# A change to a kernel

A Trainium2 kernel in raw Bass. Each change is traced through the code before it is run; then its result is given, and at the end why.

## The inputs

The reference program's inputs, by name, type and shape:

~~~text
x: float32 [8, 256, 256]
ctx_1024: float32 [8, 256, 256]
L0_xattn_Wq: float32 [256, 256]
L0_xattn_bq: float32 [256]
L0_xattn_Wk: float32 [256, 256]
L0_xattn_bk: float32 [256]
L0_xattn_Wv: float32 [256, 256]
L0_xattn_bv: float32 [256]
L0_xattn_Wo: float32 [256, 256]
L0_xattn_bo: float32 [256]
L0_ffn_router_w1: float32 [256, 128]
L0_ffn_router_w2: float32 [128, 16]
L0_ffn_w1: float32 [16, 256, 512]
L0_ffn_w2: float32 [16, 256, 512]
L0_ffn_w3: float32 [16, 512, 256]
L1_xattn_Wq: float32 [1024, 256]
L1_xattn_bq: float32 [1024]
L1_xattn_Wk: float32 [1024, 256]
L1_xattn_bk: float32 [1024]
L1_xattn_Wv: float32 [1024, 256]
L1_xattn_bv: float32 [1024]
L1_xattn_Wo: float32 [256, 1024]
L1_ffn_router_w: float32 [8, 256]
L1_ffn_w1: float32 [256, 3072]
L1_ffn_w2: float32 [3072, 256]
L2_ffn_ln_gamma: float32 [256]
L2_ffn_ln_beta: float32 [256]
L2_ffn_fc1_q: int32 [256, 1024]
L2_ffn_fc1_scales: float32 [2, 1024]
L2_ffn_fc1_bias: float32 [1024]
L2_ffn_fc2_q: int32 [1024, 256]
L2_ffn_fc2_scales: float32 [8, 256]
L2_ffn_fc2_bias: float32 [256]
L3_xattn_in_proj_weight: float32 [768, 256]
L3_xattn_in_proj_bias: float32 [768]
L3_xattn_out_proj_weight: float32 [256, 256]
L3_xattn_out_proj_bias: float32 [256]
L3_ffn_weight: float32 [256, 256]
L3_ffn_bias: float32 [256]
~~~

## The kernel

This version passes the check below. Parts that the changes do not touch are left out, as marked.

~~~python
from contextlib import ExitStack
import concourse.bass as bass
from concourse import mybir
P = 128
F32 = mybir.dt.float32
F32R = mybir.dt.float32r
I32 = mybir.dt.int32
U32 = mybir.dt.uint32
ALU = mybir.AluOpType
ACT = mybir.ActivationFunctionType
AX = mybir.AxisListType
B, S, D = 8, 256, 256
# ... lines 13 to 24 left out
def norm_stats(nc, dve, src, sem, buf, tile0, n, count, at=0):
# ... lines 26 to 35 left out
def norm_rstd(nc, pool, chip, sem, buf, n, count, at=0):
    pool.wait_ge(sem["veps"], count + 1)
    nc.gpsimd.tensor_tensor(buf.rstd[:, at:at + n], buf.veps[:, at:at + n], chip.minus_half[:, 0:n], ALU.pow).then_inc(sem["rstd"], 1)
def norm_apply(nc, dve, src, sem, buf, tile0, n, count, out, sem_out, at=0):
# ... lines 40 to 65 left out
def head_attention(nc, chip, stage, w, prefetch):
    H, HD = 16, 64
    SCALE = HD ** -0.5
    E = H * HD
    NCH = E // P
    HPC = P // HD
# ... lines 72 to 91 left out
    def rows(h):
        return (slice(0, HD), slice(HD, P)) if h % 2 == 0 else (slice(HD, P), slice(0, HD))
# ... lines 94 to 100 left out
    with ExitStack() as ctx:
# ... lines 102 to 126 left out
        sem = stage_semaphores(nc, chip, stage,
                   "stats aggr veps rstd hn zeros proj0 proj1 out ctx ctx_hi ctx_lo hT_hi hT_lo k_hi k_lo "
                   "q_hi q_lo vb score nmax prob rinv probn T probT pv oT oT_lo Wo_hi Wo_lo xadd wload x x_rest "
# ... lines 130 to 135 left out
        def placed(f, what, i):
            return sem[f"{what}_placed{i}"], 16 * COPIES[what] * (f + 1)
# ... lines 138 to 148 left out
        def _(sp):
# ... lines 150 to 159 left out
            def place(f, what, i):
                sp.wait_ge(sem[what + "_lo"], f * NCH + (i + 1) * CPR)
                hi, lo = fresh[what]
                for half in range(2):
                    own, other = rows(half)
                    heads = slice(2 * CPR * i + half, 2 * CPR * (i + 1), 2)
                    copies = [(k_hi, own, hi), (k_hi, other, hi), (k_lo, own, lo)] if what == "k" else [(q2, own, hi), (q2, other, lo)]
                    for to, at, part in copies:
                        sp.dma_start(to[at, heads, :].bitcast(F32), part[own, :, :].bitcast(F32)).then_inc(placed(f, what, i)[0], 16)
            def places(b, more, part=None):
                for s in range(NU):
                    for name, f in rounds_at(s, b, more, delay=1):
                        if name != "hT" and name[0] != "v":
                            place(f, *name)
                    if s == LAG + 2 and part is not None:
                        prefetch.part(sp, sem["wload"], part)
# ... lines 176 to 178 left out
            for what in "kq":
                place(0, what, 0)
# ... lines 181 to 190 left out
        def _(pe):
# ... lines 192 to 201 left out
            def front(f, name):
# ... lines 203 to 216 left out
                elif name[0] == "v":
                    half, j = divmod(name[1], TB)
                    passes = [(c, wt, kc) for c, wt in ((ctx_hi, W_hi), (ctx_hi, W_lo), (ctx_lo, W_hi)) for kc in range(KC)]
                    for n, (c, wt, kc) in enumerate(passes):
                        last = nc.tensor.matmul(ps[:, :], c[:, kc, j * P:(j + 1) * P], wt[:, kc, half * BANK:(half + 1) * BANK],
                                                start=(n == 0), stop=(n == len(passes) - 1))
                else:
                    hi, lo = (ctx_hi, ctx_lo) if name[0] == "k" else (hT_hi, hT_lo)
                    passes = [(wt, x, kc) for wt, x in ((W_hi, hi), (W_hi, lo), (W_lo, hi)) for kc in range(KC)]
                    for o in range(CPR):
                        c = name[1] * CPR + o
                        for n, (wt, x, kc) in enumerate(passes):
# ... lines 229 to 231 left out
            def scores(b, u):
                c, hh, qt = unit(u)
                if qt == 0 and c % CPR == 0:
                    pe.wait_ge(*placed(b, "k", c // CPR))
                    pe.wait_ge(*placed(b, "q", c // CPR))
# ... lines 237 to 248 left out
                last.then_inc(sem["T"], 1)
            def weighted_values(b, c):
# ... lines 251 to 254 left out
                for kc in range(KC):
                    for i in range(2):
                        at = (2 * c + i) * HD
                        last = nc.tensor.matmul(ps_o[c % 2][i * HD:(i + 1) * HD, :], vb[:, kc, at:at + HD], probT[:, c % 2, kc, i, :],
                                                start=(kc == 0), stop=(kc == KC - 1))
                last.then_inc(sem["pv"], 1)
            def output(b):
# ... lines 262 to 267 left out
                for qt in range(TB):
                    for c in range(NCH):
                        passes = (oT_hi[:, c, qt, :], w.Wo_hi), (oT_hi[:, c, qt, :], w.Wo_lo), (oT_lo(c)[:, qt, :], w.Wo_hi)
                        for n, (o, wt) in enumerate(passes):
# ... lines 272 to 389 left out
        def _(act):
# ... lines 391 to 398 left out
            def high_part(what, f, c):
                act.wait_ge(*projected(f, (what, c // CPR)))
                k, o = rounds.index((what, c // CPR)) % NPB, c % CPR
                if o == 0:
                    if c > 0:
                        act.wait_ge(*placed(f, what, c // CPR - 1))
                    elif not first(f):
                        act.wait_ge(*placed(f - 1, what, NKQ - 1))
# ... lines 407 to 412 left out
                    for c in range(name[1] * CPR, (name[1] + 1) * CPR):
                        high_part(name[0], f, c)
            def exponentials(b, u):
                act.wait_ge(sem["nmax"], b * NU + u + 1)
                for i in range(2):
                    last = nc.scalar.activation(prob[:, u % NPROB, i, :], ps_score[u % NB][:, i, :], ACT.Exp,
                                                bias=nmax[:, u % NPROB, i:i + 1], accum_out=rsum[:, u % NPROB, i:i + 1])
                last.then_inc(sem["prob"], 1)
            def keep_probT(b, u):
                c, hh, qt = unit(u)
                act.wait_ge(sem["T"], b * NU + u + 1)
                if qt == 0:
                    after(act, sem["pv"], b * NCH + c - 1)
                nc.scalar.copy(probT[:, c % 2, :, :, qt * P:(qt + 1) * P], ps_T[u % 2][:, :, :, :]).then_inc(sem["probT"], 1)
            def keep_output(b, c):
                act.wait_ge(sem["pv"], b * NCH + c + 1)
                nc.scalar.activation(oT_hi[:, c, :, :], ps_o[c % 2][:, :].rearrange("p (q s) -> p q s", q=TB), ACT.Identity,
                                     bias=w.bv[:, c:c + 1]).then_inc(sem["oT"], 1)
            def batch(b, more):
                for s in range(NU):
                    for name, f in rounds_at(s, b, more, delay=1):
                        read_round(f, name)
                    if s >= LAG:
                        keep_probT(b, s - LAG)
                    elif not first(b):
                        keep_probT(b - 1, NU + s - LAG)
                    exponentials(b, s)
                    if s > LAG and (s - LAG) % TB == 0:
                        keep_output(b, (s - LAG) // TB - 1)
                    elif s <= LAG and (NU + s - LAG) % TB == 0 and not first(b):
                        keep_output(b - 1, (NU + s - LAG) // TB - 1)
                    if more and s == CTX_STEP:
                        context_high(b + 1)
            for h in range(2):
                own, other = rows(h)
                finite = chip.ident[other, :].unsqueeze(1).unsqueeze(1).to_broadcast([HD, NCH, KC, P])
                last = nc.scalar.activation(k_lo[other, :, :].rearrange("p (c h) (a b) -> p c h a b", h=2, b=P)[:, :, h, :, :], finite, ACT.Copy, scale=0.0)
            last.then_inc(sem["zeros"], 1)
            context_high(0)
            for name in early:
                read_round(0, name)
            batch(0, True)
            with act.Fori(1, B - 1) as b:
                batch(b, True)
            batch(B - 1, False)
            for u in range(NU - LAG, NU + 1):
                if u < NU:
                    keep_probT(B - 1, u)
                if u % TB == 0:
                    keep_output(B - 1, u // TB - 1)
        @block.gpsimd
        def _(pool):
            chip.sems.clear_last_stage(nc)
            norm_rstd(nc, pool, chip, sem, nb, TB, 0)
            nc.gpsimd.tensor_copy(w.Wo_hi, w.WoT).then_inc(sem["Wo_hi"], 1)
            norm_rstd(nc, pool, chip, sem, nb, TB, 1)
            pool.wait_ge(sem["Wo_hi"], 1)
            nc.gpsimd.tensor_tensor(w.Wo_lo, w.WoT, w.Wo_hi.bitcast(F32), ALU.subtract).then_inc(sem["Wo_lo"], 1)
            with pool.Fori(2, B) as f:
                norm_rstd(nc, pool, chip, sem, nb, TB, f)
def narrow_head_attention(nc, chip, stage, w, prefetch, late=(), x_rest=(), linear=None, out=None, start=()):
    H, HD = 16, 16
    SCALE = HD ** -0.5
    E = H * HD
    NCH = E // P
    NPAIR = H // 2
    NT = B * NPAIR
    PPU = 4
    NUNIT = NT // PPU
    UPB = NPAIR // PPU
    PPG = 2
    NG = NT // PPG
    GPB = NPAIR // PPG
    RING = 4
    NPT = 4
    NO = 4
    NV = 3
    NPROJ = 3
    LAG = 7
    HALF = 64
# ... lines 493 to 498 stand in the diff
        EVENTS += [(8 * f - 10, 0, "hT", f), (8 * f - 8, 0, "q", f), (8 * f - 6 if f != 0 else -12, 0, "k", f),
                   (8 * f - 2, 1, "v", f), (8 * f + 20, 3, "out", f)]
    for u in range(NUNIT):
        EVENTS += [(4 * u + 4, 2, "mT", u), (4 * u + LAG + 6, 2, "OT", u), (4 * u + LAG + 8, 2, "BT", u)]
    BLOCK, TOP, TINY = 32, 7.5, 1e-30
    NBLK = TB * D // BLOCK
    ROUND = 1.5 * 2.0 ** 23
    EXPONENT = 0x7F800000
    ITEMS = range(B + 1) if linear else ()
    def item_step(i, k=0):
        return 8 * (i - 1) + 22 + k + (2 if i == B - 1 and k >= 3 else 0)
    for i in ITEMS:
        EVENTS.append((item_step(i) + 13, 4, "XT", i))
        if i > 0:
            EVENTS.append((item_step(i) + 17, 4, "lin", i - 1))
    EVENTS.sort()
    LAST = EVENTS[-1][0] + 1
    BANK_OF = {(kind, n): i % NPROJ for i, (s, o, kind, n) in enumerate(EVENTS)}
    BEFORE = {(kind, n): EVENTS[i - NPROJ][2:] if i >= NPROJ else None for i, (s, o, kind, n) in enumerate(EVENTS)}
    def rounds_at(s):
        return [(kind, n) for at, o, kind, n in EVENTS if at == s]
    def group_at(s):
        n, odd = divmod(s - LAG - PPG, PPG)
        return n if not odd and 0 <= n < NG else None
    with ExitStack() as ctx:
        def sb(name, shape, dt=F32):
            return ctx.enter_context(nc.sbuf_tensor(f"{stage}_{name}", shape, dt))
        def pb(name, shape):
            return ctx.enter_context(nc.psum_tensor(f"{stage}_{name}", shape, F32))
        nb = norm_buffers(nc, ctx, stage, TB)
        hn = sb("hn", [P, TB, D])
        hT_hi, hT_lo = sb("hT_hi", [P, KC, S], F32R), sb("hT_lo", [P, KC, S], F32R)
        ctxT = sb("ctxT", [P, KC, S])
        ctx_hi, ctx_lo = sb("ctx_hi", [P, KC, S], F32R), sb("ctx_lo", [P, KC, S], F32R)
        W_hi = [sb(f"W{kind}_hi", [P, KC, E], F32R) for kind in "qkv"]
        weights = {kind: (W, hi, lo) for kind, W, hi, lo in zip("qkv", (w.WqT, w.WkT, w.WvT), W_hi, (w.Wq_lo, w.Wk_lo, w.Wv_lo))}
        k_hi, k_lo, q_hi, q_lo = (sb(n, [P, NCH, S], F32R) for n in ("k_hi", "k_lo", "q_hi", "q_lo"))
        qa, ka = (sb(n, [P, RING, PPU, S], F32R) for n in ("qa", "ka"))
        vb = sb("vb", [P, NV, TB, H, STRIP])
        row_of_ones = sb("row_of_ones", [K2 - K1, S], F32R)
        probT = sb("probT", [P, NPT, 2, KC, S])
        osb = sb("osb", [P, NO, S])
        on = sb("on", [P, 2, TB, P])
        oT = sb("oT", [P, NCH, TB, P])
        nmax = sb("nmax", [P, 2, TB, 2 * PPU])
        m_hi, m_lo = (sb(n, [2 * PPU, 2, S], F32R) for n in ("m_hi", "m_lo"))
        rinv = sb("rinv", [P, 2, 2 * TB * PPU])
        if linear:
            lb = norm_buffers(nc, ctx, stage + "_l", TB)
            amax, qscale, iscale = (sb(n, [P, NBLK]) for n in ("amax", "qscale", "iscale"))
            l_hn, v, grid, low, t_, up, rows_, WT, xT = (linear.work[:, n, :, :] for n in range(9))
        ps_s = [pb(f"s{i}", [P, TB, S]) for i in range(2)]
        ps_t = [pb(f"t{i}", [P, KC, S]) for i in range(2)]
        ps_o = pb("o", [P, S])
        ps_proj = [pb(f"proj{i}", [P, BANK]) for i in range(NPROJ)]
        sem = stage_semaphores(nc, chip, stage,
                               "stats aggr veps rstd hn ones bq W_hi W_lo ctx ctx_hi ctx_lo xbias wload late x_next x_rest "
                               "row_of_ones ka_ones x_first ident k_raw q_raw v_raw consts hTp qp kp vp mTp OTp BTp outp hT_hi hT_lo q_hi q_lo k_hi k_lo vb m_hi m_lo rinv on oT xadd "
                               "score nmax st exp pv osb qrow0 qrow1 qrow2 qrow3 krow0 krow1 krow2 krow3 mrow0 mrow1"
                               + (" l_stats l_aggr l_veps l_rstd l_hn amax qscale iscale v grid unit low big t_ up upp step rows_ "
                                  "XTp linp kept l_xbias l_xadd stored" if linear else ""))
        l_sem = {name: sem["l_" + name] for name in "stats aggr veps rstd hn".split()} if linear else None
        projected = {"hT": "hTp", "q": "qp", "k": "kp", "v": "vp", "mT": "mTp", "OT": "OTp", "BT": "BTp", "out": "outp", "XT": "XTp", "lin": "linp"}
        consumed = {"hT": "hT_lo", "q": "q_lo", "k": "k_lo", "v": "vb", "mT": "m_lo", "OT": "on", "BT": "oT", "out": "xadd", "XT": "kept", "lin": "l_xadd"}
        ROWS = 2 * 3 * 16
        def placed(kind, u):
            return sem[f"{kind}row{u % RING}"], ROWS * (u // RING + 1)
        def three(a_hi, a_lo, b_hi, b_lo):
            return [(a, b, kc) for a, b in ((a_hi, b_hi), (a_hi, b_lo), (a_lo, b_hi)) for kc in range(KC)]
        def bank(kind, n):
            return ps_proj[BANK_OF[kind, n]]
        block = ctx.enter_context(nc.Block())
        @block.sync
        def _(sp):
            def context(f):
# ... lines 574 to 585 stand in the diff
            def place_unit(u):
                if u >= RING:
                    sp.wait_ge(sem["st"], 2 * PPU * (u - RING + 1))
                place("q", u)
                place("k", u)
            context(0)
            for name, dst, src in start:
                sp.dma_start(dst, src).then_inc(sem[name], 16)
            sp.wait_ge(sem["row_of_ones"], 1)
            for i in range(2):
                sp.dma_start(ka[i * HALF + K1:i * HALF + K2, :, :, :].rearrange("r g p s -> r (g p) s").bitcast(F32),
# ... lines 597 to 604 stand in the diff
                if u % UPB == 0 and u // UPB + 1 < B:
                    context(u // UPB + 1)
            if linear:
                for n in range(B):
                    sp.wait_ge(sem["l_xadd"], n + 1)
                    for j in range(n * TB, (n + 1) * TB):
                        sp.dma_start(out[j * P:(j + 1) * P, :], chip.x[:, j, :]).then_inc(sem["stored"], 16)
                sp.wait_ge(sem["stored"], 16 * TILES)
        @block.tensor
        def _(pe):
            def project(kind, n):
                if BEFORE[kind, n] is not None:
                    was, m = BEFORE[kind, n]
                    pe.wait_ge(sem[consumed[was]], m + 1)
                ps = bank(kind, n)
                if kind == "hT":
                    if n == 0 and start:
                        pe.wait_ge(sem["ident"], 16)
                    pe.wait_ge(sem["hn"], n + 1)
                    for j in range(TB):
                        for kc in range(KC):
                            last = nc.tensor.transpose(ps[:, kc * S + j * P:kc * S + (j + 1) * P], hn[:, j, kc * P:(kc + 1) * P], chip.ident[:, :])
                elif kind in "qkv":
                    if n == 0:
                        pe.wait_ge(sem["W_lo"], "kqv".index(kind) + 1)
                    _, hi, lo = weights[kind]
                    if kind == "q":
                        pe.wait_ge(sem["hT_lo"], n + 1)
                    else:
                        pe.wait_ge(sem["ctx_lo"], n + 1)
                    h_hi, h_lo = (hT_hi, hT_lo) if kind == "q" else (ctx_hi, ctx_lo)
                    for o in range(2):
                        if kind == "v":
                            passes = [(h[:, kc, o * P:(o + 1) * P], W[:, kc, :]) for h, W, kc in three(h_hi, h_lo, hi, lo)]
                        else:
                            passes = [(W[:, kc, o * P:(o + 1) * P], h[:, kc, :]) for W, h, kc in three(hi, lo, h_hi, h_lo)]
                        for i, (lhsT, rhs) in enumerate(passes):
                            last = nc.tensor.matmul(ps[:, o * S:(o + 1) * S], lhsT, rhs, start=(i == 0), stop=(i == len(passes) - 1))
                elif kind == "mT":
                    pe.wait_ge(sem["nmax"], 2 * PPU * (n + 1))
                    for qt in range(TB):
                        last = nc.tensor.transpose(ps[0:2 * PPU, qt * P:(qt + 1) * P], nmax[:, n % 2, qt, :], chip.ident[:, :])
                elif kind == "OT":
                    pe.wait_ge(sem["osb"], 2 * (n + 1))
                    for qt in range(TB):
                        for g in range(2):
                            at = (qt * 2 + g) * P
                            last = nc.tensor.transpose(ps[:, at:at + P], osb[:, (2 * n + g) % NO, qt * P:(qt + 1) * P], chip.ident[:, :])
                elif kind == "BT":
                    pe.wait_ge(sem["on"], n + 1)
                    for qt in range(TB):
                        last = nc.tensor.transpose(ps[:, qt * P:(qt + 1) * P], on[:, n % 2, qt, :], chip.ident[:, :])
                elif kind == "XT":
                    pe.wait_ge(sem["rows_"], n + 1)
                    for kc in range(KC):
                        for j in range(TB):
                            last = nc.tensor.transpose(ps[:, kc * S + j * P:kc * S + (j + 1) * P], rows_[:, j, kc * P:(kc + 1) * P], chip.ident[:, :])
                elif kind == "lin":
                    pe.wait_ge(sem["kept"], n + 2)
                    for j in range(TB):
                        for kc in range(KC):
                            last = nc.tensor.matmul(ps[:, j * D:(j + 1) * D], xT[:, kc, j * P:(j + 1) * P], WT[:, kc, :], start=(kc == 0), stop=(kc == KC - 1))
                else:
                    if n == 0 and late:
                        pe.wait_ge(sem["late"], 16 * len(late))
                    pe.wait_ge(sem["oT"], NCH * (n + 1))
                    for qt in range(TB):
                        for c in range(NCH):
                            last = nc.tensor.matmul(ps[:, qt * D:(qt + 1) * D], oT[:, c, qt, :], w.WoT[:, c, :], start=(c == 0), stop=(c == NCH - 1))
                last.then_inc(sem[projected[kind]], 1)
            def scores_and_shifted(T, t, i):
                o = 1 - i
                now, behind = 0 <= T < NT, 0 <= t < NT
                if now:
                    u, j = divmod(T, PPU)
                    if i == 0 and j == 0:
                        pe.wait_ge(*placed("q", u))
                        pe.wait_ge(*placed("k", u))
                    if T > 0:
                        pe.wait_ge(sem["nmax"], 2 * (T - 1) + i + 1)
# ... lines 685 to 692 left out
                for half in range(2):
                    if now:
                        rows = slice(i * HALF, i * HALF + K1)
                        last_s = nc.tensor.matmul(ps_s[i][:, half, :], qa[rows, u % RING, j, half * P:(half + 1) * P], ka[rows, u % RING, j, :],
                                                  start=True, stop=True)
                    if behind:
                        rows = slice(o * HALF, o * HALF + K2)
                        last_t = nc.tensor.matmul(ps_t[o][:, half, :], ka[rows, v % RING, m, half * P:(half + 1) * P], qa[rows, v % RING, m, :],
# ... lines 701 to 725 left out
        def _(dve):
# ... lines 727 to 738 left out
            def low_part(kind, f):
                lo, hi, bias = (k_lo, k_hi, w.bk) if kind == "k" else (q_lo, q_hi, w.bq)
# ... lines 741 to 744 left out
                for c in range(NCH):
                    if f > 0:
                        dve.wait_ge(*placed(kind, UPB * (f - 1) + c))
# ... lines 748 to 753 left out
            def normalise(u):
                dve.wait_ge(sem["OTp"], u + 1)
                heads = bank("OT", u)[:, :].rearrange("p (n s) -> p n s", s=STRIP)
                nc.vector.reciprocal(rinv[:, u % 2, :], heads[:, :, HD]).then_inc(sem["rinv"], 1)
                after(dve, sem["BTp"], u - 1)
                dve.wait_ge(sem["rinv"], u + 1)
                nc.vector.tensor_tensor(on[:, u % 2, :, :].rearrange("p q (h d) -> p (q h) d", d=HD), heads[:, :, 0:HD],
                                        rinv[:, u % 2, :].unsqueeze(2).to_broadcast([P, 2 * TB * PPU, HD]), ALU.mult).then_inc(sem["on"], 1)
# ... lines 762 to 769 left out
                    dve.wait_ge(sem["xbias"], b + 1)
                dve.wait_ge(sem["outp"], b + 1)
                xt = chip.x[:, b * TB:(b + 1) * TB, :]
                nc.vector.tensor_tensor(xt, xt, bank("out", b)[:, :].rearrange("p (j d) -> p j d", j=TB), ALU.add).then_inc(sem["xadd"], 1)
            def read_round(kind, n):
                if kind == "hT":
                    hT_low(n)
                elif kind in "qk":
                    low_part(kind, n)
                elif kind == "mT":
                    maxima_low(n)
                elif kind == "OT":
                    normalise(n)
                elif kind == "out":
                    add(n)
                elif kind == "lin":
                    linear_add(n)
            def linear_add(n):
                dve.wait_ge(sem["l_xbias"], n + 1)
                dve.wait_ge(sem["linp"], n + 1)
                xt = chip.x[:, n * TB:(n + 1) * TB, :]
                nc.vector.tensor_tensor(xt, xt, bank("lin", n)[:, :].rearrange("p (j d) -> p j d", j=TB), ALU.add).then_inc(sem["l_xadd"], 1)
            def quantise(i, k):
                src = (linear.W if i == 0 else l_hn[:, :, :]).rearrange("p j (n k) -> p j n k", k=BLOCK)
                blocks = lambda ap: ap.rearrange("p (j n) -> p j n", j=TB)
                if k == 0 and i > 0:
                    dve.wait_ge(sem["xadd"], i)
                    norm_stats(nc, dve, chip.x, l_sem, lb, (i - 1) * TB, TB, i - 1)
                elif k == 2 and i == B:
                    dve.wait_ge(sem["v"], i)
                    norm_apply(nc, dve, chip.x, l_sem, lb, (i - 1) * TB, TB, i - 1, l_hn, sem["l_hn"])
                elif k == 3:
                    if i == 0:
                        dve.wait_ge(sem["wload"], 32)
                    else:
                        dve.wait_ge(sem["l_hn"], i)
                    nc.vector.tensor_reduce(blocks(amax[:, :]), src, AX.X, ALU.max, apply_absolute_value=True).then_inc(sem["amax"], 1)
                    dve.wait_ge(sem["amax"], i + 1)
                    after(dve, sem["rows_"], i)
                    nc.vector.tensor_scalar(qscale[:, :], amax[:, :], 1.0 / TOP, TINY, ALU.mult, ALU.max).then_inc(sem["qscale"], 1)
                elif k == 4:
                    dve.wait_ge(sem["qscale"], i + 1)
                    nc.vector.reciprocal(iscale[:, :], qscale[:, :]).then_inc(sem["iscale"], 1)
                    dve.wait_ge(sem["iscale"], i + 1)
                    nc.vector.tensor_tensor(v[:, :, :].rearrange("p j (n k) -> p j n k", k=BLOCK), src,
                                            blocks(iscale[:, :]).unsqueeze(3).to_broadcast([P, TB, NBLK // TB, BLOCK]), ALU.mult).then_inc(sem["v"], 1)
                elif k == 5:
                    dve.wait_ge(sem["v"], i + 1)
                    after(dve, sem["upp"], i)
                    nc.vector.tensor_scalar(grid[:, :, :].bitcast(U32), v[:, :, :].bitcast(U32), EXPONENT, None, ALU.bitwise_and).then_inc(sem["grid"], 1)
                    dve.wait_ge(sem["grid"], i + 1)
                    nc.vector.tensor_scalar(grid[:, :, :], grid[:, :, :], 1.0, 1.0 / 8, ALU.max, ALU.mult).then_inc(sem["unit"], 1)
                elif k == 6:
                    dve.wait_ge(sem["unit"], i + 1)
                    nc.vector.scalar_tensor_tensor(low[:, :, :], grid[:, :, :], -0.5, v[:, :, :], ALU.mult, ALU.add).then_inc(sem["low"], 1)
                    dve.wait_ge(sem["low"], i + 1)
                    nc.vector.scalar_tensor_tensor(t_[:, :, :], grid[:, :, :], ROUND, low[:, :, :], ALU.mult, ALU.add).then_inc(sem["big"], 1)
                elif k == 7:
                    dve.wait_ge(sem["big"], i + 1)
                    nc.vector.scalar_tensor_tensor(t_[:, :, :], grid[:, :, :], -ROUND, t_[:, :, :], ALU.mult, ALU.add).then_inc(sem["t_"], 1)
                    dve.wait_ge(sem["t_"], i + 1)
                    nc.vector.tensor_tensor(up[:, :, :], t_[:, :, :], low[:, :, :], ALU.is_lt).then_inc(sem["up"], 1)
                elif k == 8 and i == B:
                    dve.wait_ge(sem["up"], i + 1)
                    nc.vector.tensor_tensor(up[:, :, :], up[:, :, :], grid[:, :, :], ALU.mult).then_inc(sem["upp"], 1)
                    dve.wait_ge(sem["upp"], i + 1)
                    nc.vector.tensor_tensor(t_[:, :, :], t_[:, :, :], up[:, :, :], ALU.add).then_inc(sem["step"], 1)
                    dve.wait_ge(sem["step"], i + 1)
                    dve.wait_ge(sem["XTp"], i)
                    nc.vector.tensor_tensor(rows_[:, :, :].rearrange("p j (n k) -> p j n k", k=BLOCK), t_[:, :, :].rearrange("p j (n k) -> p j n k", k=BLOCK),
                                            blocks(qscale[:, :]).unsqueeze(3).to_broadcast([P, TB, NBLK // TB, BLOCK]), ALU.mult).then_inc(sem["rows_"], 1)
            for T in range(FIRST, LAST + 1):
                if 0 <= T < NT:
                    largest(T, 0)
                for this in rounds_at(T - 1):
                    read_round(*this)
                if 0 <= T < NT:
                    largest(T, 1)
                for i in ITEMS:
                    for k in range(9):
# ... lines 850 to 856 stand in the diff
                            dve.wait_ge(sem["x_next"], 16)
# ... lines 858 to 864 stand in the diff
                    weights_low("k")
                if T == APPLY:
                    weights_low("q")
                    weights_low("v")
        @block.scalar
        def _(act):
            def weights_high(kind):
                W, hi, lo = weights[kind]
                if start:
                    act.wait_ge(sem[kind + "_raw"], 16 if kind == "v" else 32)
                if kind == "q":
                    nc.scalar.activation(hi[:, :, :], W, ACT.Copy, scale=SCALE).then_inc(sem["W_hi"], 1)
                else:
                    nc.scalar.copy(hi[:, :, :], W).then_inc(sem["W_hi"], 1)
            def context_high(f):
                act.wait_ge(sem["ctx"], 16 * KC * (f + 1))
                after(act, sem["vp"], f)
                nc.scalar.copy(ctx_hi[:, :, :], ctxT[:, :, :]).then_inc(sem["ctx_hi"], 1)
            def hT_high(f):
                act.wait_ge(sem["hTp"], f + 1)
                after(act, sem["qp"], f)
                nc.scalar.copy(hT_hi[:, :, :], bank("hT", f)[:, :].rearrange("p (k s) -> p k s", k=KC)).then_inc(sem["hT_hi"], 1)
            def high_part(kind, f):
                hi, bias = (k_hi, w.bk) if kind == "k" else (q_hi, w.bq)
                act.wait_ge(sem[kind + "p"], f + 1)
                if kind == "q" and f == 0:
                    act.wait_ge(sem["bq"], 1)
                ps = bank(kind, f)
                for c in range(NCH):
                    if f > 0:
                        act.wait_ge(*placed(kind, UPB * (f - 1) + c))
                    last = nc.scalar.activation(hi[:, c, :], ps[:, c * S:(c + 1) * S], ACT.Identity, bias=bias[:, c:c + 1])
                last.then_inc(sem[kind + "_hi"], 1)
            def keep_v(f):
                if f == 0:
                    act.wait_ge(sem["ones"], 1)
                act.wait_ge(sem["vp"], f + 1)
                after(act, sem["pv"], GPB * (f - NV + 1))
                nc.scalar.copy(vb[:, f % NV, :, :, 0:HD], bank("v", f)[:, :].rearrange("p (j h d) -> p j h d", j=TB, d=HD)).then_inc(sem["vb"], 1)
            def maxima_high(u):
                act.wait_ge(sem["mTp"], u + 1)
                if u >= 2:
                    act.wait_ge(sem[f"mrow{u % 2}"], 64 * (u // 2))
                nc.scalar.copy(m_hi[:, u % 2, :], bank("mT", u)[0:2 * PPU, 0:S]).then_inc(sem["m_hi"], 1)
            def place_maxima(u, t):
                part, name = (m_hi, "m_hi") if t == 0 else (m_lo, "m_lo")
                act.wait_ge(sem[name], u + 1)
                if t == 0 and u >= RING:
                    act.wait_ge(sem["st"], 2 * PPU * (u - RING + 1))
                for i in range(2):
                    row = i * HALF + K1 + t
                    act.dma_start(qa[row:row + 1, u % RING, :, :].bitcast(F32),
                                  part[i * PPU:(i + 1) * PPU, u % 2, :].bitcast(F32)).then_inc(sem[f"mrow{u % 2}"], 16)
            def keep_oT(u):
                b, c = divmod(u, UPB)
                if u == 0 and late:
                    act.wait_ge(sem["late"], 16 * len(late))
                act.wait_ge(sem["BTp"], u + 1)
                after(act, sem["outp"], b)
                nc.scalar.activation(oT[:, c, :, :], bank("BT", u)[:, 0:S].rearrange("p (q s) -> p q s", q=TB), ACT.Identity,
                                     bias=w.bv[:, c:c + 1]).then_inc(sem["oT"], 1)
            def keep_output(n):
                act.wait_ge(sem["pv"], n + 1)
                after(act, sem["OTp"], (n - NO) // 2 + 1)
                nc.scalar.copy(osb[:, n % NO, :], ps_o[:, :]).then_inc(sem["osb"], 1)
            def exponentials(t, i):
                act.wait_ge(sem["st"], 2 * t + (1 - i) + 1)
                after(act, sem["pv"], (t - NPT) // PPG + 1)
                nc.scalar.activation(probT[:, t % NPT, i, :, :], ps_t[i][:, :, :], ACT.Exp).then_inc(sem["exp"], 1)
            def read_round(kind, n):
                if kind == "hT":
                    hT_high(n)
                elif kind in "qk":
                    high_part(kind, n)
                elif kind == "v":
                    keep_v(n)
                elif kind == "mT":
                    maxima_high(n)
                elif kind == "BT":
                    keep_oT(n)
                elif kind == "XT":
                    keep_rows(n)
            def keep_rows(i):
                act.wait_ge(sem["XTp"], i + 1)
                after(act, sem["linp"], i - 1)
                nc.scalar.copy((WT if i == 0 else xT)[:, :, :], bank("XT", i)[:, :].rearrange("p (k s) -> p k s", k=KC)).then_inc(sem["kept"], 1)
            for T in range(FIRST, LAST + 1):
                t = T - LAG
                if T == STATS:
                    weights_high("k")
                if T == APPLY:
                    weights_high("q")
                    weights_high("v")
                    for dst, src in x_rest[:1]:
                        act.dma_start(dst, src).then_inc(sem["x_next"], 16)
                    for dst, src in late:
                        act.dma_start(dst, src).then_inc(sem["late"], 16)
                    for dst, src in x_rest[1:]:
# ... lines 963 to 968 stand in the diff
                if 0 <= t < NT:
                    exponentials(t, 1)
                for kind, n in rounds_at(T - 1):
                    if kind == "mT":
                        place_maxima(n, 0)
                if group_at(T - 1) is not None:
                    keep_output(group_at(T - 1))
                if 0 <= t < NT:
                    exponentials(t, 0)
                for kind, n in rounds_at(T - 1):
                    if kind == "mT":
                        place_maxima(n, 1)
                if T == (STATS if linear else NPAIR):
                    loads = prefetch(act, sem["wload"])
            act.wait_ge(sem["wload"], 16 * loads)
        @block.gpsimd
        def _(pool):
            chip.sems.clear_last_stage(nc)
            nc.gpsimd.memset(row_of_ones[:, :].bitcast(F32), 1.0).then_inc(sem["row_of_ones"], 1)
            if start:
                nc.gpsimd.memset(chip.minus_half[:, :], -0.5).then_inc(sem["consts"], 1)
                nc.gpsimd.memset(vb[:, :, :, :, :], 1.0).then_inc(sem["ones"], 1)
                pool.wait_ge(sem["consts"], 1)
            def output_bias(b):
                if w.bo is not None:
                    if b == 0 and late:
                        pool.wait_ge(sem["late"], 16 * len(late))
                    pool.wait_ge(sem["hn"], b + 1)
                    for j in range(TB):
                        last = nc.gpsimd.tensor_tensor(chip.x[:, b * TB + j, :], chip.x[:, b * TB + j, :], w.bo, ALU.add)
                    last.then_inc(sem["xbias"], 1)
            def context_low(f):
                pool.wait_ge(sem["ctx_hi"], f + 1)
                nc.gpsimd.tensor_tensor(ctx_lo[:, :, :], ctxT[:, :, :], ctx_hi[:, :, :].bitcast(F32), ALU.subtract).then_inc(sem["ctx_lo"], 1)
            def linear_norm(n):
                norm_rstd(nc, pool, chip, l_sem, lb, TB, n)
                if n == B - 1:
                    return
                pool.wait_ge(sem["l_rstd"], n + 1)
                after(pool, sem["v"], n + 1)
                for j in range(TB):
                    last = nc.gpsimd.tensor_scalar(l_hn[:, j, :], chip.x[:, n * TB + j, :], lb.mv[:, j, 0:1], lb.rstd[:, j:j + 1], ALU.subtract, ALU.mult)
                last.then_inc(sem["l_hn"], 1)
            def linear_bias(n):
                pool.wait_ge(sem["l_hn"], n + 1)
                xt = chip.x[:, n * TB:(n + 1) * TB, :]
                nc.gpsimd.tensor_tensor(xt, xt, linear.bias.unsqueeze(1).to_broadcast([P, TB, D]), ALU.add).then_inc(sem["l_xbias"], 1)
            def scale_rows(i):
                pool.wait_ge(sem["up"], i + 1)
                nc.gpsimd.tensor_tensor(up[:, :, :], up[:, :, :], grid[:, :, :], ALU.mult).then_inc(sem["upp"], 1)
                pool.wait_ge(sem["upp"], i + 1)
                nc.gpsimd.tensor_tensor(t_[:, :, :], t_[:, :, :], up[:, :, :], ALU.add).then_inc(sem["step"], 1)
                pool.wait_ge(sem["step"], i + 1)
                after(pool, sem["XTp"], i)
                for j in range(TB):
                    last = nc.gpsimd.tensor_tensor(rows_[:, j, :].rearrange("p (n k) -> p n k", k=BLOCK), t_[:, j, :].rearrange("p (n k) -> p n k", k=BLOCK),
                                                   qscale[:, j * NBLK // TB:(j + 1) * NBLK // TB].unsqueeze(2).to_broadcast([P, NBLK // TB, BLOCK]), ALU.mult)
                last.then_inc(sem["rows_"], 1)
            for T in range(FIRST, LAST + 1):
                for f in range(B):
                    if T == 8 * f + STATS:
                        norm_rstd(nc, pool, chip, sem, nb, TB, f)
                    if T == (8 * f + CTX if f != 0 else FIRST):
                        context_low(f)
                    if T == 8 * f + 4:
                        output_bias(f)
                if T == FIRST and not start:
                    nc.gpsimd.memset(vb[:, :, :, :, :], 1.0).then_inc(sem["ones"], 1)
                for i in ITEMS:
                    if i > 0 and T == item_step(i):
                        linear_norm(i - 1)
                    if i > 0 and T == item_step(i) + 4:
                        linear_bias(i - 1)
                    if i < B and T == item_step(i, 8):
                        scale_rows(i)
def expert_choice_ffn(nc, chip, stage, w, prefetch, heads):
    E, CAP, FF = 16, 64, 512
    RH = 128
    NF = FF // P
    SLOTS = B * CAP // P
# ... lines 1049 to 1052 left out
    with ExitStack() as ctx:
# ... lines 1054 to 1066 left out
        place = sb("place", [P, CAP], U32)
# ... lines 1068 to 1088 left out
        sem = stage_semaphores(nc, chip, stage,
                   "stats aggr veps rstd hn hTp hT hidden routerT logit top next nmax exp slotp slot "
                   "saved heads_hi heads_lo rows_due gathered0 gathered1 rowsTp rowsT up gate y y_hi y_lo rowsT_lo W_hi W_lo down weighted added wload raw")
# ... lines 1092 to 1117 left out
        def _(pe):
# ... lines 1119 to 1150 left out
            def up(e, q):
                pe.wait_ge(sem["W_lo"], 3 * (e + 1))
                pe.wait_ge(sem["rowsT_lo"], (e + 1) * KC)
                for f in range(NF):
                    after(pe, sem["y"], e * NF + f - 1)
                    for n, ps in enumerate((ps_gate, ps_value)):
                        for kc in range(KC):
                            for i, (W, h) in enumerate(three(matrix(W_hi[q], n), matrix(W_lo[q], n), rowsT_hi, rowsT_lo)):
# ... lines 1159 to 1161 left out
            def down(e, q):
                def product(s, fs):
                    for f in fs:
                        if s == 0 or f == NF - 1:
                            pe.wait_ge(sem["y_lo"], e * NF + f + 1)
                        for i, (h, W) in enumerate(three(y_hi, y_lo, matrix(W_hi[q], 2), matrix(W_lo[q], 2))):
# ... lines 1168 to 1202 left out
        def _(dve):
            def choose():
# ... lines 1205 to 1214 left out
                for i in range(CAP // TOP):
                    these = slice(i * TOP, (i + 1) * TOP)
                    then(nc.vector.max(best[:, these], prob[:, :]))
                    then(nc.vector.max_index(place[:, these], best[:, these], prob[:, :]))
# ... lines 1219 to 1223 left out
                for twice in range(2):
                    nc.vector.tensor_scalar(slots[:, 0, twice, :], best[:, :], rinv[:, :], None, ALU.mult)
                    last = nc.vector.tensor_copy(slots[:, 1, twice, :], place[:, :])
# ... lines 1227 to 1229 left out
                for i, out in enumerate((weight, token)):
# ... lines 1231 to 1267 left out
            def heads_low():
                for n, what in enumerate("kqv"):
# ... lines 1270 to 1408 left out
def context_attention(nc, chip, stage, prefetch, w, q):
    with ExitStack() as ctx:
# ... lines 1411 to 1428 left out
        sem = stage_semaphores(nc, chip, stage, "stats aggr veps rstd hn hTp hT score nmax prob T probT rinv out xadd ctxT ctxr wload raw taken")
        block = ctx.enter_context(nc.Block())
        @block.sync
        def _(sp):
# ... lines 1433 to 1438 left out
            for k, done in enumerate(chip.scattered):
# ... lines 1440 to 1474 left out
                last.then_inc(sem["T"], 1)
# ... lines 1476 to 1551 left out
        def _(act):
# ... lines 1553 to 1558 left out
                after(act, sem["T"], b)
# ... lines 1560 to 1565 left out
                act.wait_ge(sem["T"], b + 1)
                nc.scalar.copy(probT[:, :, :, :], ps_T[:, :, :, :]).then_inc(sem["probT"], 1)
            for k, done in enumerate(chip.scattered):
# ... lines 1569 to 1614 left out
    q.sem = semaphores(stage, "stats aggr veps rstd hn hTp hT hT_hi hT_lo dequant W_hi W_lo half_b2 up y y_hi y_lo down hb xres xadd wload")
    sa, sem = q.sa, q.sem
# ... lines 1617 to 1656 left out
def quantised_ffn(nc, chip, stage, w, prefetch, q):
    F = 1024
    NF = F // P
    with ExitStack() as ctx:
# ... lines 1661 to 1664 left out
        na, h, hT_hi, hT_lo, sa, sem = q.na, q.h, q.hT_hi, q.hT_lo, q.sa, q.sem
# ... lines 1666 to 1682 left out
        def _(pe):
            def up(g):
                pe.wait_ge(sem["hT_lo"], (g + 1) * KC)
                for f in range(NF):
                    after(pe, sem["y"], g * NF + f - 1)
                    for kc in range(KC):
                        for i, (Wp, h) in enumerate(three(W_hi[0], W_lo[0], hT_hi, hT_lo)):
# ... lines 1690 to 1692 left out
            def down(g):
                for t in range(GT):
                    if t % 2 == 0:
                        after(pe, sem["xadd"], g * 2 + t // 2 - 1)
                    for f in range(NF):
                        if t == 0:
                            pe.wait_ge(sem["y_lo"], g * NF + f + 1)
                        for i, (h, Wp) in enumerate(three(y_hi, y_lo, W_hi[1], W_lo[1])):
# ... lines 1701 to 1773 left out
def top2_experts(nc, chip, stage, w, prefetch):
# ... lines 1775 to 1778 left out
    NCH = sum(WIDTHS) // P
# ... lines 1780 to 1786 left out
    with ExitStack() as ctx:
# ... lines 1788 to 1842 left out
        sem = stage_semaphores(nc, chip, stage,
                   "consts late cleared stats aggr veps rstd hn saved hTp hT routed score top both rank W_hi W_lo_pool W_lo_dve col pair rows table "
                   "gathered0 gathered1 gathered2 gathered3 gathered4 gathered5 hT_last scoreT scorep rowsTp rowsT rowsT_lo up relu sq yTp y_hi y_lo down z")
# ... lines 1846 to 1863 left out
        def _(sp):
            sp.dma_start(route[:, :], chip.route_dram).then_inc(sem["consts"], 16)
            for part in prefetch.late_parts:
                prefetch.part(sp, sem["late"], part)
# ... lines 1868 to 1875 left out
        def _(pe):
# ... lines 1877 to 1913 left out
            def up(t, at):
                pe.wait_ge(sem["rowsT_lo"], t + 1)
                after(pe, sem["relu"], t - 1)
                for kc in range(KC):
                    for i, (h, W) in enumerate(three(rowsT_hi, rowsT_lo, W1_hi, W1_lo)):
# ... lines 1919 to 1927 left out
            def down(t, at):
                pe.wait_ge(sem["y_lo"], t + 1)
                after(pe, sem["z"], t - 1)
                for f in range(NFT):
                    for i, (h, W) in enumerate(three(y_hi, y_lo, W2_hi, W2_lo)):
# ... lines 1933 to 1959 left out
        def _(dve):
# ... lines 1961 to 1992 left out
            def choose(place):
                countdown = w.countdown.unsqueeze(1).to_broadcast([P, TILES, E])
                source = (score, rest)[place]
                then(nc.vector.tensor_reduce(best[:, place, :], source[:, :, :], AX.X, ALU.max))
                then(nc.vector.tensor_tensor(key[:, :, :], source[:, :, :], spread(best[:, place, :]), ALU.is_equal))
                then(nc.vector.tensor_tensor(key[:, :, :], key[:, :, :], countdown, ALU.mult))
                then(nc.vector.tensor_reduce(keymax[:, place, :], key[:, :, :], AX.X, ALU.max))
                then(nc.vector.tensor_tensor(onehot[:, place, :, :], spread(keymax[:, place, :]), countdown, ALU.is_equal))
# ... lines 2001 to 2233 left out
    def fetch(sp, sem, late=True):
# ... lines 2235 to 2277 left out
def load_top2(a, at, parts, high):
# ... lines 2279 to 2295 left out
    prefetch.part = lambda sp, sem, i: fetch(sp, sem, [(w.W2[:, i * each:(i + 1) * each, :], W2[:, i * each:(i + 1) * each, :])])
# ... lines 2297 to 2381 left out
def arrays_of(i):
# ... lines 2383 to 2418 left out
    over = lambda row: np.broadcast_to(np.asarray(row, np.float32), (P, len(row)))
# ... lines 2420 to 2436 left out
~~~

## The check

Each version is built for the chip and then run in the instruction-level simulator with its race detector on. The run must end, and the outputs must be finite and agree with the reference within bounds. A version can fail by a data race, a semaphore race, a deadlock, NaN or inf, wrong values, a read of memory that it has not written, or a refusal by the build. The simulator fills memory that was never written with NaN and refuses most reads of bytes that still belong to an earlier tile.

## Change 1, to the kernel above

~~~diff
--- before.py
+++ after.py
@@ -493,6 +493,7 @@
     K1, K2 = 3 * HD, 3 * HD + 2
     STRIP = 2 * HD
     STATS, APPLY, CTX = -14, -13, -9
+    SECOND = -8
     FIRST = STATS
     EVENTS = []
     for f in range(B):
@@ -574,12 +575,12 @@
                 after(sp, sem["ctx_lo"], f)
                 for kc in range(KC):
                     sp.dma_start(ctxT[:, kc, :], chip.ctxT_dram[kc * P:(kc + 1) * P, f * S:(f + 1) * S]).then_inc(sem["ctx"], 16)
-            def place(kind, u):
+            def place(kind, u, halves=(0, 1)):
                 f, c = divmod(u, UPB)
                 hi, lo, to = (q_hi, q_lo, qa) if kind == "q" else (k_hi, k_lo, ka)
                 sp.wait_ge(sem[kind + "_lo"], f + 1)
                 for t, part in enumerate((hi, lo, hi) if kind == "q" else (hi, hi, lo)):
-                    for i in range(2):
+                    for i in halves:
                         row = i * HALF + t * HD
                         sp.dma_start(to[row:row + HD, u % RING, :, :].bitcast(F32),
                                      part[i * HALF:(i + 1) * HALF, c, :].bitcast(F32)).then_inc(placed(kind, u)[0], 16)
@@ -597,8 +598,8 @@
                              row_of_ones[:, :].bitcast(F32).unsqueeze(1).to_broadcast([K2 - K1, RING * PPU, S])).then_inc(sem["ka_ones"], 16)
             context(1)
             place("k", 0)
+            place("q", 0, halves=(0,))
             place("k", 1)
-            place("q", 0)
             place("q", 1)
             for u in range(2, NUNIT):
                 place_unit(u)
@@ -850,7 +851,7 @@
                         if T == item_step(i, k):
                             quantise(i, k)
                 for f in range(B):
-                    if T == 8 * f + STATS:
+                    if T == (8 * f + STATS if f != 1 else SECOND):
                         if f == 0 and start:
                             dve.wait_ge(sem["x_first"], 16)
                         if f == 1 and x_rest:
@@ -858,7 +859,7 @@
                         if f == 2 and x_rest:
                             dve.wait_ge(sem["x_rest"], 16)
                         norm_stats(nc, dve, chip.x, sem, nb, f * TB, TB, f)
-                    if T == 8 * f + APPLY:
+                    if T == (8 * f + APPLY if f != 1 else SECOND):
                         after(dve, sem["hTp"], f)
                         norm_apply(nc, dve, chip.x, sem, nb, f * TB, TB, f, hn, sem["hn"])
                 if T == STATS:
@@ -963,6 +964,11 @@
                         act.dma_start(dst, src).then_inc(sem["x_rest"], 16)
                 for this in rounds_at(T - 1):
                     read_round(*this)
+                if T == SECOND + 1:
+                    act.wait_ge(sem["q_lo"], 1)
+                    for third, part in enumerate((q_hi, q_lo, q_hi)):
+                        row = HALF + third * HD
+                        act.dma_start(qa[row:row + HD, 0, :, :].bitcast(F32), part[HALF:2 * HALF, 0, :].bitcast(F32)).then_inc(placed("q", 0)[0], 16)
                 for f in range(B):
                     if T == (8 * f + CTX if f != 0 else FIRST):
                         context_high(f)
~~~

### Trace

1. Hunks in order.
 - The constant `SECOND = -8`.
 - `place` on the sync queue gets `halves=(0, 1)`, which touches `qa`, `ka`, `qrow*` and `krow*`.
 - The order on sync becomes k0, q0 with `halves=(0,)`, k1, q1.
 - Vector statistics of f = 1 move from T = -6 to T = -8 (`chip.x`, `nb`, `stats`/`aggr`/`veps`).
 - The apply of f = 1 moves from T = -5 to T = -8 (`hn`, sem `hn`, `hTp`).
 - The scalar queue at T = -7 gets a wait on `q_lo` and three DMAs into `qa` rows from 64, slot 0, incrementing `qrow0`.

2. Constants: HD = 16, HALF = 64, K1 = 48, K2 = 50, NCH = 2, UPB = 2, PPU = 4, RING = 4, NUNIT = 16, ROWS = 96. Early events are k0 at -12, hT0 at -10, q0 at -8, v0 and hT1 at -2, and q1 at 0. Vector and Scalar read a round one step later: k0 at -11, hT0 at -9, q0 at -7.

3. Is every row of `qa` slot 0 still written? Sync with i = 0 writes rows 0-15, 16-31 and 32-47 from `part[0:64, 0, :]` in the order hi, lo, hi. The scalar loop uses `row = HALF + third * HD`, giving 64, 80 and 96, each 16 rows, from `part[HALF:2 * HALF, 0, :]` of q_hi, q_lo, q_hi. The old loop with i = 1 had `row = 64 + t * 16`, the same parts, and c = 0 because divmod(0, 2) = (0, 0). The destination is [16, 4, 256] and the source [64, 256], 16384 elements each, with the same bitcast. The six copies are the same ones, so the values are unchanged. Each access starts at its partition range through dim 0, and no later dim steps over partitions.

4. Count on `qrow0`: sync gives 3 * 16 = 48 and scalar 3 * 16 = 48, together 96 = `ROWS * (0 // 4 + 1)`. Units 1, 2 and 3 keep 6 copies each through the default halves, and k is unchanged. Unit 4 goes to 192.

5. Can the wait for 96 be met by other increments now that two queues feed one semaphore? The Trainium skill's DMA page warns that two DMAs in flight sharing a semaphore make an intermediate value meaningless. Here 96 is the sum of all six, so it is reached only when every one has landed. The next increments are from `place("q", 4)`, behind `sp.wait_ge(sem["st"], 2 * PPU * (u - RING + 1))` = 8. The eight `st` counts belong to tiles of unit 0, and PE waits `pe.wait_ge(*placed("q", u))` with u = 0 before that unit's scores. Unit 4's increments cannot precede 96. No wait uses 48.

6. Are the sources ready for the scalar DMAs? `act.wait_ge(sem["q_lo"], 1)` is the same condition sync uses, `sem[kind + "_lo"], f + 1` = 1. The q_hi source was written by the Scalar engine's own activation in `high_part("q", 0)` just before. Queue order alone would not make that data visible to a DMA, so the path must be through q_lo. The low part subtracts q_hi on Vector, so it must follow q_hi's completion; its wait lies in left-out lines 741-744. Sync relies on that path for the same bytes across engines, and the low part's data dependence requires it.

7. Are the sources overwritten too soon? `high_part("q", 1)` runs on Scalar at T = 1 and for c = 0 waits `placed("q", 0)`, `qrow0 >= 96`, which includes the scalar DMAs. Vector's `low_part` has the printed wait `dve.wait_ge(*placed(kind, UPB * (f - 1) + c))`, again 96 for c = 0. Both cover the three new reads.

8. Neighbouring rows of the new destination: `place_maxima` writes rows 48, 49, 112 and 113. The new copies end at row 111. The `ka_ones` copy goes to `ka`. No overlap. The only PE reads of qa slot 0 follow the scores wait on 96; the shifted product of the same unit comes 7 tiles later.

9. Vector at T = -8, f = 1. Counts stay in order, f = 0 at -14/-13, f = 1 at -8, f = 2 at 2/3. The loop calls `norm_stats` and then `norm_apply` in one step. Does the apply get its rstd? It comes from `norm_rstd` on Pool, placed at T = 8 - 14 = -6, after a `veps` wait of 2. T labels do not synchronise engines, so what matters is Pool's queue: `norm_rstd` 0, `context_low(0)`, perhaps the memset of vb, then `norm_rstd` 1. Nothing of steps -13 to -7 stands between. `context_low(0)` needs `ctx_hi >= 1`, given by Scalar at T = -14. The Pool path is free of Vector's later work. The rstd wait inside `norm_apply` is in left-out lines; the engine crossing existed when the two calls were adjacent steps, with no printed wait on rstd between them, so it can only sit in that function.

10. Buffer reuse in `nb`: is veps or rstd overwritten early? `norm_apply` 0 consumes rstd 0 on Vector at -13, before `norm_stats` 1, and Pool's pow 0 had then completed its read of veps. Pool writes rstd 1 only after `veps >= 2`, which Vector gives after apply 0. The sequence on Vector among normalisation calls is the former one; only the position of `low_part("q", 0)` relative to it differs, and that touches q_lo, q_hi and a PSUM bank.

11. `hn` overwrite: `after(dve, sem["hTp"], f)` with f = 1 waits for hTp 1, so PE's transposes of batch 0 have finished reading. PE's hT 0 needs `hn >= 1` from T = -13 and `ident`; the k0 round before it needs W_lo 1 and ctx_lo 1, both from steps -14. Its BEFORE is None. hTp 1 therefore arrives without anything Vector does after -8.

12. x data for f = 1: `dve.wait_ge(sem["x_next"], 16)` stays ahead of `norm_stats`. That DMA is issued by Scalar at T = APPLY = -13, ahead of the new wait at -7. Its predecessors wait on raw weights loaded by sync's `start` copies, ahead of sync's waits on q_lo. `output_bias(1)` still writes x only after `hn >= 2`, following the apply's reads.

13. Deadlock through the new Scalar wait: Scalar at -7 waits for q_lo 1. Vector produces it at -7, after -8's waits (x_next, rstd 2, hTp 1), none of which needs Scalar past -9. It then needs q_hi 1 from Scalar, which `read_round` issued just before the new block, and qp 1 from PE, which needs hT_lo 1 (Vector, -9, before SECOND) and W_lo 2 (-13). `bq` has no producer in Pool or the printed loop, so it comes from left-out Vector helpers called no later than -13 or before the loop. No cycle closes.

14. Sync order: q0's half waits q_lo 1 before k1 is placed. k1 feeds `krow1`, needed only by unit 1 and by k's batch 1 at T = 3; neither precedes q_lo 1. `context(1)` stays ahead of all. Later context loads and units are unaltered.

15. Names: `q_hi`, `q_lo`, `HALF`, `HD`, `qa` and `placed` are all in the enclosing scope; `act.dma_start` is a legal issuer, and both sides are SBUF of one dtype, so no cast needs GpSimd. No new space is taken.

16. Weighing: no fault was found. The riskiest new access is the scalar queue's read of q_hi and q_lo partitions 64-127, closed in front by `act.wait_ge(sem["q_lo"], 1)` and behind by the waits on `placed(kind, UPB * (f - 1) + c)`, as six copies still make 96. The residual doubt lies in the left-out insides of `norm_stats` and `norm_apply`, now called back to back. The forecast is a pass.

Verdict before the run: it passes the check (chance of passing: 91 in 100).

### Result

The version passed the check.

## Why change 1 passed

A near version deadlocked:

~~~text
DeadlockException: Deadlock detected!
simulate(): machine quiescent with 48 timeline(s) still parked — deadlock:
  core 0 I-2164: parked on SemWait { wait: SyncWait { sync_type: semaphore, id: 153, ant_name: Some("a0_hT_hi"), wait_mode: sem_ge_imm, wait_value: Some(2), wait_reg: None }, receive_overhead_ns: 7 }
  core 0 I-2753: parked on SemWait { wait: SyncWait { sync_type: semaphore, id: 168, ant_name: Some("a0_st"), wait_mode: sem_ge_imm, wait_value: Some(5), wait_reg: None }, receive_overhead_ns: 8 }
[cut]
~~~

From that version to this one:

~~~diff
--- before.py
+++ after.py
@@ -967,6 +967,6 @@
                 if T == SECOND + 1:
                     act.wait_ge(sem["q_lo"], 1)
-                    for t, part in enumerate((q_hi, q_lo, q_hi)):
-                        row = HALF + t * HD
+                    for third, part in enumerate((q_hi, q_lo, q_hi)):
+                        row = HALF + third * HD
                         act.dma_start(qa[row:row + HD, 0, :, :].bitcast(F32), part[HALF:2 * HALF, 0, :].bitcast(F32)).then_inc(placed("q", 0)[0], 16)
                 for f in range(B):
~~~

It holds because the new block on the Scalar queue leaves `t` alone. Each trip of that loop sets `t = T - LAG` once. After the new block, the same trip still tests `if 0 <= t < NT:` before `exponentials(t, 1)` and again before `exponentials(t, 0)`.

The block runs at `SECOND + 1`, T = -7, where t is -14, so neither call is made. `for third, part in enumerate((q_hi, q_lo, q_hi)):` keeps that value.

The near version used `t` as the loop variable and left it at 2. Both calls would then be emitted for tile 2 at T = -7. The first waits for `2 * t + (1 - i) + 1`, which is 4 + 0 + 1 = 5. The message shows exactly that: `a0_st` with `wait_value: Some(5)`.

Scalar's queue stops there. Its `hT_high(1)` comes at T = -1, so `a0_hT_hi` never reaches 2, the other parked wait that the cut message shows. `place_maxima(0, ...)` also stands behind it. The shifted products of unit 0 likely need those maxima rows before they can raise `st`, though PE's wait for them is left out.

The deciding rule, that a Python loop variable rebinds the enclosing name, comes from the code. The copies themselves are the same in both versions: three on Scalar plus three on sync still give `ROWS` = 96.

The trace in hindsight. The forecast was right. Steps 3 to 8 and 13 give sound reasons for the moved copies and the new wait, but the trace missed the place closest to breaking. Step 3 quoted `third` and step 15 checked names, yet neither asked whether the loop variable could disturb `t`, which `exponentials` uses later in the same trip.

Steps 6, 9, 11 and 13 rested partly on left-out lines: `low_part`, `norm_apply`, `after`, and the source of `bq`. Step 12 assumed what `start` loads. The pass settles, for the simulator, the doubt in step 16 over `norm_stats` and `norm_apply` called back to back. A chip run is not run.

To carry over. When a block with its own loop is inserted into an unrolled builder loop, check that its loop variable does not rebind a name, here `t`, that later lines of the same trip use to choose instructions and wait values.
